# Order of the vector engine's start-up work around token tile 2: the low-part split of the first routed-weight transpose and the layernorm statistics of tile 4

A Trainium2 kernel in raw Bass, reviewed for correctness before it was run.

## The reference

~~~python
import numpy as np
import jax
import jax.numpy as jnp
def _softmax(x, axis=-1):
    return jax.nn.softmax(x, axis=axis)
def _gelu(x):
    return jax.nn.gelu(x, approximate=True)
def _silu(x):
    return jax.nn.silu(x)
def _sigmoid(x):
    return jax.nn.sigmoid(x)
def _layernorm(x, axis=-1, eps=1e-05):
    m = jnp.mean(x, axis=axis, keepdims=True)
    v = jnp.var(x, axis=axis, keepdims=True)
    return (x - m) / jnp.sqrt(v + eps)
def _scatter_add(tgt, idx, src, axis=0):
    return tgt.at[idx].add(src)
def _segment_sum(src, seg, n):
    return jax.ops.segment_sum(src, seg, n)
kernel_name = 'mk_xattn_ffn_d1_seqx_r4_7d979f'
def setup_inputs(seed: int=0):
    np.random.seed(seed)
    _w = jnp.asarray
    def _rec_inputs():
        import jax
        import jax.numpy as jnp
        _rk = jax.random.key(seed)
        x = -0.000125 + 0.9999 * jax.random.normal(jax.random.fold_in(_rk, 1), (2, 512, 1024), jnp.float32)
        _lenS = 512 - jax.random.randint(jax.random.fold_in(_rk, 7), (2,), 0, max(1, 512 // 4) + 1, jnp.int32)
        _lenS2 = 1024 - jax.random.randint(jax.random.fold_in(_rk, 8), (2,), 0, max(1, 1024 // 4) + 1, jnp.int32)
        _ctx_4096P = jax.random.normal(jax.random.fold_in(_rk, 11), (2, 16, 1024), jnp.float32)
        _ctx_4096c = jax.random.dirichlet(jax.random.fold_in(_rk, 511), 0.3 * jnp.ones((16,), jnp.float32), (2, 1024))
        _ctx_4096t = jnp.einsum('bsk,bkd->bsd', _ctx_4096c, _ctx_4096P)
        _ctx_4096t = _ctx_4096t * jax.lax.rsqrt(jnp.mean(jnp.square(_ctx_4096t)) + 1e-12) * 0.953939
        ctx_4096 = -5.72187e-05 + 0.999849 * (_ctx_4096t + 0.3 * jax.random.normal(jax.random.fold_in(_rk, 611), (2, 1024, 1024), jnp.float32))
        return (x, ctx_4096)
    x, ctx_4096 = _rec_inputs()
    def _L0_xattn_setup():
        import jax, jax.numpy as jnp
        import numpy as np
        QMIN = 0.0
        QMAX = 255.0
        def fake_quant(x, scale, zp):
            s = scale.reshape(())
            z = zp.reshape(())
            q = jnp.clip(jnp.round(x / s + z), QMIN, QMAX)
            return (q - z) * s
        key = jax.random.key(seed)
        k1, k2 = jax.random.split(key)
        B, M, K, N = (4, 512, 1024, 1024)
        x1 = jax.random.normal(k1, (B, M, K), dtype=jnp.float32)
        x2 = jax.random.normal(k2, (B, K, N), dtype=jnp.float32)
        x1_scale = jnp.full((1,), 8.0 / 255.0, dtype=jnp.float32)
        x1_zp = jnp.full((1,), 128.0, dtype=jnp.float32)
        x2_scale = jnp.full((1,), 8.0 / 255.0, dtype=jnp.float32)
        x2_zp = jnp.full((1,), 128.0, dtype=jnp.float32)
        return {'x1': x1, 'x2': x2, 'x1_scale': x1_scale, 'x1_zp': x1_zp, 'x2_scale': x2_scale, 'x2_zp': x2_zp}
    _L0_xattn_all = _L0_xattn_setup()
    _L0_xattn_in = {k: v for k, v in _L0_xattn_all.items() if k in ('x1_scale', 'x1_zp', 'x2_scale', 'x2_zp')}
    del _L0_xattn_all
    def _L0_ffn_setup():
        import jax, jax.numpy as jnp
        import numpy as np
        R = 16
        LORA_ALPHA = 16
        SCALING = LORA_ALPHA / R
        key = jax.random.key(seed)
        kx, kr, ka = jax.random.split(key, 3)
        B, S, D, DO, E = (4, 512, 1024, 1024, 8)
        x = jax.random.normal(kx, (B, S, D), dtype=jnp.float32)
        bound_r = 1.0 / np.sqrt(D)
        route_w = jax.random.uniform(kr, (E, D), jnp.float32, -bound_r, bound_r)
        bound_a = 1.0 / np.sqrt(D)
        A = jax.random.uniform(ka, (E, R, D), jnp.float32, -bound_a, bound_a)
        kb = jax.random.fold_in(key, 7)
        Bw = jax.random.normal(kb, (E, DO, R), dtype=jnp.float32) * 0.02
        return {'x': x, 'route_w': route_w, 'A': A, 'Bw': Bw}
    _L0_ffn_all = _L0_ffn_setup()
    _L0_ffn_in = {k: v for k, v in _L0_ffn_all.items() if k in ('route_w', 'A', 'Bw')}
    del _L0_ffn_all
    return {'x': x, 'ctx_4096': ctx_4096, 'L0_xattn_x1_scale': _L0_xattn_in['x1_scale'], 'L0_xattn_x1_zp': _L0_xattn_in['x1_zp'], 'L0_xattn_x2_scale': _L0_xattn_in['x2_scale'], 'L0_xattn_x2_zp': _L0_xattn_in['x2_zp'], 'L0_ffn_route_w': _L0_ffn_in['route_w'], 'L0_ffn_A': _L0_ffn_in['A'], 'L0_ffn_Bw': _L0_ffn_in['Bw']}
def reference(x, ctx_4096, L0_xattn_x1_scale, L0_xattn_x1_zp, L0_xattn_x2_scale, L0_xattn_x2_zp, L0_ffn_route_w, L0_ffn_A, L0_ffn_Bw):
    import jax
    import jax.numpy as jnp
    def _L0_xattn_ref(x1, x2, x1_scale, x1_zp, x2_scale, x2_zp):
        import jax, jax.numpy as jnp
        import numpy as np
        QMIN = 0.0
        QMAX = 255.0
        def fake_quant(x, scale, zp):
            s = scale.reshape(())
            z = zp.reshape(())
            q = jnp.clip(jnp.round(x / s + z), QMIN, QMAX)
            return (q - z) * s
        q1 = fake_quant(x1, x1_scale, x1_zp)
        q2 = fake_quant(x2, x2_scale, x2_zp)
        return jnp.matmul(q1, q2)
    def _L0_ffn_ref(x, route_w, A, Bw):
        import jax, jax.numpy as jnp
        import numpy as np
        R = 16
        LORA_ALPHA = 16
        SCALING = LORA_ALPHA / R
        logits = jnp.einsum('bsd,ed->bse', x, route_w)
        topk_v, topk_idx = jax.lax.top_k(logits, 1)
        E = logits.shape[-1]
        route_weight = jax.nn.one_hot(topk_idx[..., 0], E, dtype=logits.dtype) * topk_v
        h = jnp.einsum('bsd,erd->bser', x, A)
        wh = route_weight[..., None] * h
        out = jnp.einsum('bser,eor->bso', wh, Bw) * SCALING
        return out
    x = x + _L0_xattn_ref(_layernorm(x, axis=-1), ctx_4096, L0_xattn_x1_scale, L0_xattn_x1_zp, L0_xattn_x2_scale, L0_xattn_x2_zp)
    x = x + _L0_ffn_ref(_layernorm(x, axis=-1), L0_ffn_route_w, L0_ffn_A, L0_ffn_Bw)
    return x
_drawn_inputs = setup_inputs
def setup_inputs(seed=0):
    import zlib
    import numpy as np
    out = dict(_drawn_inputs(seed))
    spreads = {}
    factors = {'L0_ffn_route_w': 8.0, 'L0_ffn_A': 8.0, 'L0_ffn_Bw': 8.0}
    for name, (base, spread) in spreads.items():
        noise = np.random.default_rng([zlib.crc32(name.encode()), seed]).standard_normal(out[name].shape)
        drawn = base * np.exp(spread * noise) if base else spread * noise
        out[name] = jnp.asarray(drawn.astype(out[name].dtype))
    for name, factor in factors.items():
        out[name] = (out[name] * factor).astype(out[name].dtype)
    return out
~~~

## The kernel before

This version passed the check below.

~~~python
from contextlib import ExitStack
import concourse.bass as bass
from concourse import mybir
ALU = mybir.AluOpType
ACT = mybir.ActivationFunctionType
F32 = mybir.dt.float32
BF16 = mybir.dt.bfloat16
I16 = mybir.dt.int16
F32R = mybir.dt.float32r
U8 = mybir.dt.uint8
U32 = mybir.dt.uint32
I32 = mybir.dt.int32
P = 128
EPS = 1e-5
QMAX = 255.0
def build(nc, x, ctx_in, given_in, w_in, b_in, out):
    B, S, D = x.shape
    N = ctx_in.shape[2]
    ER = b_in.shape[0]
    T = B * S // P
    K = D // P
    H = 512
    W = w_in.shape[1] // K
    E = W - ER
    R = ER // E
    assert ER == P and N == 2 * H and D == N and T == 8 and K == 8 and B == 2 and E == 8
    x_dram = x.rearrange("b s d -> (b s) d").rearrange("(t p) d -> t p d", p=P)
    out_dram = out.rearrange("b s d -> (b s) d").rearrange("(t p) d -> t p d", p=P)
    ctx_dram = ctx_in.rearrange("b (j c p) n -> b j p c n", p=P, c=2)
    with ExitStack() as stack:
        def sb(name, shape, dt):
            return stack.enter_context(nc.sbuf_tensor(name, shape, dt))
        def bank(name, shape, dt):
            return stack.enter_context(nc.psum_tensor(name, shape, dt))
        def sem(name):
            return stack.enter_context(nc.semaphore(name))
        x_all = sb("x_all", [P, T, D], F32)
        ctx_f = sb("ctx_f", [P, B, K, N], F32)
        ctx_r = sb("ctx_r", [P, 2, N], I16)
        ctx_rp = sb("ctx_rp", [P, 4, N], I16)
        q2 = sb("q2", [P, B * K, N], BF16)
        q1_u8 = sb("q1_u8", [P, 2, D], U8)
        a1 = sb("a1", [P, 2, D], BF16)
        a1T = sb("a1T", [P, 2, K, P], BF16)
        x2 = sb("x2", [P, 3, N], F32)
        x2T = sb("x2T", [P, 2, K, P], F32)
        squares = sb("squares", [P, N], BF16)
        wT = sb("wT", [P, K, W], F32)
        bT = sb("bT", [P, N], F32)
        b_hi = sb("b_hi", [P, N], F32R)
        b_lo = sb("b_lo", [P, N], F32R)
        w_fold = sb("w_fold", [P, 7, W], F32)
        w_sum = sb("w_sum", [P, W], F32)
        lh = sb("lh", [P, 2, W], F32)
        wh = sb("wh", [P, ER], F32)
        whT_hi = sb("whT_hi", [P, P], F32R)
        whT_lo = sb("whT_lo", [P, P], F32R)
        ident = sb("ident", [P, P], F32)
        ident_b = sb("ident_b", [P, P], BF16)
        ones = sb("ones", [P, P], F32)
        expert = sb("expert", [P, ER], F32)
        stats = sb("stats", [P, 12], F32)
        mean_var = sb("mean_var", [P, 2], F32)
        ln1 = sb("ln1", [P, 8, T], F32)
        scale1 = sb("scale1", [P, T], F32)
        shift1 = sb("shift1", [P, T], F32)
        a1_sum = sb("a1_sum", [P, T], F32)
        ln2 = sb("ln2", [P, 8, T], F32)
        top8 = sb("top8", [P, 8], F32)
        top_at = sb("top_at", [P, 8], U32)
        given = sb("given", [P, 4], F32)
        zi_u8 = sb("zi_u8", [P, 1], U8)
        fixed = sb("fixed", [P, 9], F32)
        rest = sb("rest", [P, 3, P], BF16)
        rest_f = sb("rest_f", [P, 2, P], F32)
        flag = sb("flag", [P, 1], I32)
        g_s1, g_z1, g_s2, g_z2 = (given[:, i:i + 1] for i in range(4))
        r_s1, r_s2, zi1, neg_zi1, f1, k_f1, s12, neg_s12z2, neg_s12 = (fixed[:, i:i + 1] for i in range(9))
        MEAN, VAR, INV, ROOT, E1, E2, E3, NSCALE = range(8)
        SUM0, SUM1, NMEAN, SQSUM, VAR2, INV2, COEF, U = range(8)
        p_t1 = bank("p_t1", [P, K * P], BF16)
        p_main = bank("p_main", [P, 2, H], F32)
        p_t2 = bank("p_t2", [P, 2, H], F32)
        p_s2 = bank("p_s2", [P, H], F32)
        p_s3 = bank("p_s3", [P, 2, H], F32)
        p_whT = p_s2[:, 256:256 + P]
        given_landed = sem("given_landed")
        x0_half = sem("x0_half")
        x_in = [sem(f"x_in{i}") for i in range(2)]
        ctx_sem = [sem(f"ctx_in{j}") for j in range(K // 2)]
        w_landed, b_landed = sem("w_landed"), sem("b_landed")
        const_set, const_ready = sem("const_set"), sem("const_ready")
        fixed_ready, rest_ready = sem("fixed_ready"), sem("rest_ready")
        dve_step, pool_step = sem("dve_step"), sem("pool_step")
        inv1_ready, root_ready, ln1_ready = sem("inv1_ready"), sem("root_ready"), sem("ln1_ready")
        q1_ready, a1_ready, t1_done, a1T_ready = sem("q1_ready"), sem("a1_ready"), sem("t1_done"), sem("a1T_ready")
        pool_rounded, q2_ready = sem("pool_rounded"), sem("q2_ready")
        pool_clipped = sem("pool_clipped")
        main_done, x2_ready, t2_done, x2T_ready = sem("main_done"), sem("x2_ready"), sem("t2_done"), sem("x2T_ready")
        mean2_ready, sq_ready = sem("mean2_ready"), sem("sq_ready")
        s2_done, wh_ready, t3_done = sem("s2_done"), sem("wh_ready"), sem("t3_done")
        whT_hi_ready, whT_ready = sem("whT_hi_ready"), sem("whT_ready")
        s3_done, res_ready = sem("s3_done"), sem("res_ready")
        out_stored = [sem(f"out_stored{i}") for i in range(2)]
        last_stored = [sem(f"last_stored{i}") for i in range(4)]
        w_folded = sem("w_folded")
        w_sum_done, w_sum_ready, b_hi_ready, b_lo_ready = sem("w_sum_done"), sem("w_sum_ready"), sem("b_hi_ready"), sem("b_lo_ready")
        block = stack.enter_context(nc.Block())
        POOL_ROUNDS = ((0, 3), (0, 5)) + tuple((1, k) for k in range(K))
        READ_AT = (4, 6) + tuple(K + k + 1 for k in range(K))
        @block.sync
        def _(sp):
            def load_x(t):
                if t >= 2:
                    sp.wait_ge(x_in[t % 2], 16 * (t // 2))
                sp.dma_start(x_all[:, t, :], x_dram[t]).then_inc(x_in[t % 2], 16)
            def load_ctx(b, j):
                if b:
                    sp.wait_ge(ctx_sem[j], 16)
                sp.dma_start(ctx_f[:, b, 2 * j:2 * j + 2, :], ctx_dram[b, j]).then_inc(ctx_sem[j], 16)
            sp.dma_start(x_all[:, 0, 0:H], x_dram[0][:, 0:H]).then_inc(x0_half, 16)
            sp.dma_start(x_all[:, 0, H:D], x_dram[0][:, H:D]).then_inc(x_in[0], 16)
            load_x(1)
            for j in range(3):
                load_ctx(0, j)
            load_x(2)
            load_ctx(0, 3)
            sp.dma_start(wT[:, :, :], w_in.rearrange("p (k w) -> p k w", w=W)).then_inc(w_landed, 16)
            load_x(3)
            sp.dma_start(bT[:, :], b_in).then_inc(b_landed, 16)
            load_x(4)
            for j in range(3):
                load_ctx(1, j)
            load_x(5)
            load_ctx(1, 3)
            load_x(6)
            load_x(7)
            def transpose_a1(t, p):
                sp.wait_ge(a1_ready, t + 1)
                sp.wait_ge(main_done, 2 * t - 2)
                sp.wait_ge(a1T_ready, 16 * t)
                sp.dma_start_transpose(a1T[:, p, :, :], a1[:, p, :]).then_inc(a1T_ready, 16)
            def store(t, p):
                sp.wait_ge(res_ready, 2 * t + 2)
                sp.dma_start(out_dram[bass.ds(t, 1)].rearrange("a p d -> p a d"), x_all[:, bass.ds(t, 1), :]).then_inc(out_stored[p], 16)
            transpose_a1(4, 0)
            store(0, 0)
            transpose_a1(5, 1)
            store(1, 1)
            transpose_a1(6, 0)
            store(2, 0)
            transpose_a1(7, 1)
            store(3, 1)
            store(4, 0)
            store(5, 1)
            for t in range(T - 2, T):
                for h in range(2):
                    sp.wait_ge(res_ready, 2 * t + h + 1)
                    sp.dma_start(out_dram[t][:, H * h:H * h + H], x_all[:, t, H * h:H * h + H]).then_inc(last_stored[2 * (t % 2) + h], 16)
            for h in range(2):
                sp.wait_ge(out_stored[h], 16 * (T // 2 - 1))
            for stored in last_stored:
                sp.wait_ge(stored, 16)
        @block.gpsimd
        def _(pool):
            steps = [0]
            def link(ins):
                steps[0] += 1
                ins.then_inc(pool_step, 1)
                pool.wait_ge(pool_step, steps[0])
            nc.gpsimd.memset(ident_b[:, :], 0.0).then_inc(const_set, 1)
            nc.gpsimd.memset(ident[:, :], 0.0).then_inc(const_set, 1)
            for n, m in enumerate((ident_b, ident)):
                pool.wait_ge(const_set, n + 1)
                nc.gpsimd.affine_select(out=m[:, :], in_=m[:, :], compare_op=ALU.not_equal, fill=1.0, base=0,
                                        pattern=[[-1, P]], channel_multiplier=1).then_inc(const_ready, 1)
            nc.gpsimd.memset(ones[:, :], 1.0).then_inc(const_ready, 1)
            nc.gpsimd.iota(expert[:, :], [[1, E], [0, R]], base=0, channel_multiplier=0,
                           allow_small_or_imprecise_dtypes=True).then_inc(const_ready, 1)
            def ln1_finish(t):
                def col(i):
                    return ln1[:, i, t:t + 1]
                pool.wait_ge(root_ready, t + 1)
                link(nc.gpsimd.tensor_tensor(col(E1), col(ROOT), col(ROOT), ALU.mult))
                link(nc.gpsimd.tensor_tensor(col(E2), col(E1), col(VAR), ALU.mult))
                link(nc.gpsimd.tensor_scalar(col(E3), col(E2), 0.5, -1.5, ALU.mult, ALU.add))
                link(nc.gpsimd.tensor_scalar(col(NSCALE), col(E3), col(ROOT), r_s1, ALU.mult, ALU.mult))
                nc.gpsimd.tensor_scalar(scale1[:, t:t + 1], col(NSCALE), -1.0, 1.0, ALU.mult, ALU.mult)
                nc.gpsimd.tensor_scalar(shift1[:, t:t + 1], col(NSCALE), col(MEAN), g_z1,
                                        ALU.mult, ALU.add).then_inc(ln1_ready, 1)
            def round_ctx(n):
                b, k = POOL_ROUNDS[n]
                pool.wait_ge(ctx_sem[k // 2], 16 * (b + 1))
                if n >= 4:
                    pool.wait_ge(q2_ready, READ_AT[n - 4])
                nc.gpsimd.tensor_scalar(ctx_rp[:, n % 4, :], ctx_f[:, b, k, :], r_s2, g_z2, ALU.mult, ALU.add).then_inc(pool_rounded, 1)
            pool.wait_ge(fixed_ready, 1)
            pool.wait_ge(ln1_ready, 1)
            ln1_finish(1)
            round_ctx(0)
            round_ctx(1)
            ln1_finish(2)
            pool.wait_ge(w_landed, 16)
            link(nc.gpsimd.tensor_tensor(w_fold[:, 0:4, :], wT[:, 0:4, :], wT[:, 4:8, :], ALU.add))
            link(nc.gpsimd.tensor_tensor(w_fold[:, 4:6, :], w_fold[:, 0:2, :], w_fold[:, 2:4, :], ALU.add))
            nc.gpsimd.tensor_tensor(w_fold[:, 6, :], w_fold[:, 4, :], w_fold[:, 5, :], ALU.add).then_inc(w_folded, 1)
            ln1_finish(3)
            for n in range(2, 2 + K):
                round_ctx(n)
                if n == 3:
                    ln1_finish(4)
            ln1_finish(5)
            ln1_finish(6)
            ln1_finish(7)
        @block.scalar
        def _(act):
            def ln1_root(t):
                act.wait_ge(inv1_ready, t + 1)
                nc.scalar.activation(ln1[:, ROOT, bass.ds(t, 1)], ln1[:, INV, bass.ds(t, 1)], ACT.Sqrt).then_inc(root_ready, 1)
            def quantise(t):
                quantise_u8(t)
                centre(t)
            def quantise_u8(t):
                p = t % 2
                act.wait_ge(ln1_ready, t + 1)
                nc.scalar.activation(q1_u8[:, bass.ds(p, 1), :], x_all[:, bass.ds(t, 1), :], ACT.Identity,
                                     scale=scale1[:, bass.ds(t, 1)], bias=shift1[:, bass.ds(t, 1)]).then_inc(q1_ready, 1)
            def centre(t):
                p = t % 2
                act.wait_ge(q1_ready, t + 1)
                nc.scalar.activation(a1[:, bass.ds(p, 1), :], q1_u8[:, bass.ds(p, 1), :], ACT.Identity, bias=neg_zi1,
                                     accum_out=a1_sum[:, bass.ds(t, 1)]).then_inc(a1_ready, 1)
            def copy_a1T(t):
                act.wait_ge(t1_done, t + 1)
                nc.scalar.copy(a1T[:, bass.ds(t % 2, 1), :, :].rearrange("p a k m -> p (a k m)"), p_t1[:, :]).then_inc(a1T_ready, 16)
            def copy_x2T(t, h):
                act.wait_ge(t2_done, 2 * t + h + 1)
                nc.scalar.copy(x2T[:, bass.ds(t % 2, 1), 4 * h:4 * h + 4, :].rearrange("p a k m -> p (a k m)"), p_t2[:, h, :]).then_inc(x2T_ready, 1)
            def square(t, buffer=None):
                act.wait_ge(mean2_ready, t + 1)
                nc.scalar.activation(squares[:, :], x2[:, bass.ds(t if buffer is None else buffer, 1), :].rearrange("p a n -> p (a n)"), ACT.Square,
                                     bias=ln2[:, NMEAN, bass.ds(t, 1)], accum_out=ln2[:, SQSUM, bass.ds(t, 1)]).then_inc(sq_ready, 1)
            def copy_whT(t):
                act.wait_ge(t3_done, t + 1)
                nc.scalar.copy(whT_hi[:, :], p_whT).then_inc(whT_hi_ready, 1)
            act.dma_start(given[:, :], given_in.rearrange("(a b) -> a b", a=1).broadcast_to([P, 4])).then_inc(given_landed, 16)
            ln1_root(0)
            act.wait_ge(fixed_ready, 1)
            quantise(0)
            ln1_root(1)
            copy_a1T(0)
            quantise_u8(1)
            centre(1)
            copy_a1T(1)
            ln1_root(2)
            quantise(2)
            act.wait_ge(main_done, 2)
            copy_a1T(2)
            copy_x2T(0, 0)
            copy_x2T(0, 1)
            ln1_root(3)
            act.wait_ge(b_landed, 16)
            nc.scalar.copy(b_hi[:, :], bT[:, :]).then_inc(b_hi_ready, 1)
            square(0)
            quantise(3)
            ln1_root(4)
            copy_x2T(1, 0)
            copy_x2T(1, 1)
            copy_whT(0)
            act.wait_ge(main_done, 4)
            copy_a1T(3)
            square(1)
            quantise(4)
            def period(t, buffer):
                act.wait_ge(s3_done, 2 * t - 4)
                copy_x2T(t - 1, 0)
                copy_whT(t - 2)
                copy_x2T(t - 1, 1)
                square(t - 1, buffer)
                ln1_root(t + 2)
                quantise(t + 2)
            with act.Fori(3, 6) as t:
                period(t, 1 + t % 2)
            for t in (6, 7):
                act.wait_ge(s3_done, 2 * t - 4)
                copy_x2T(t - 1, 0)
                copy_whT(t - 2)
                copy_x2T(t - 1, 1)
                square(t - 1, 1 + t % 2)
            copy_x2T(7, 0)
            act.wait_ge(sq_ready, 7)
            square(7, 0)
            copy_x2T(7, 1)
            act.wait_ge(s3_done, 12)
            copy_whT(6)
            act.wait_ge(s3_done, 14)
            copy_whT(7)
        @block.vector
        def _(dve):
            class Steps:
                n = 0
            def link(ins):
                Steps.n += 1
                ins.then_inc(dve_step, 1)
                dve.wait_ge(dve_step, Steps.n)
            def mark(ins):
                Steps.n += 1
                ins.then_inc(dve_step, 1)
            def seen():
                dve.wait_ge(dve_step, Steps.n)
            tt, ts, stt = nc.vector.tensor_tensor, nc.vector.tensor_scalar, nc.vector.scalar_tensor_tensor
            dve.wait_ge(given_landed, 16)
            nc.vector.reciprocal(r_s1, g_s1)
            nc.vector.tensor_copy(zi_u8[:, :], g_z1)
            link(tt(s12, g_s1, g_s2, ALU.mult))
            nc.vector.reciprocal(r_s2, g_s2)
            nc.vector.tensor_copy(zi1, zi_u8[:, :])
            link(ts(neg_zi1, zi_u8[:, :], -1.0, None, ALU.mult))
            tt(f1, g_z1, zi1, ALU.subtract)
            stt(out=neg_s12z2, in0=s12, scalar=-1.0, in1=g_z2, op0=ALU.mult, op1=ALU.mult).then_inc(fixed_ready, 1)
            def half_stats(t, h):
                return nc.vector.bn_stats(stats[:, 6 * h:6 * h + 6], x_all[:, bass.ds(t, 1), H * h:H * h + H].rearrange("p a d -> p (a d)"))
            def mean_and_var(t):
                link(nc.vector.bn_aggr(mean_var[:, :], stats[:, :]))
                ts(ln1[:, MEAN, bass.ds(t, 1)], mean_var[:, 0:1], 1.0, None, ALU.mult)
                link(ts(ln1[:, VAR, bass.ds(t, 1)], mean_var[:, 1:2], EPS, None, ALU.add))
                nc.vector.reciprocal(ln1[:, INV, bass.ds(t, 1)], ln1[:, VAR, bass.ds(t, 1)]).then_inc(inv1_ready, 1)
            def ln1_stats(t):
                dve.wait_ge(x_in[t % 2], 16 * (t // 2 + 1))
                half_stats(t, 0)
                link(half_stats(t, 1))
                mean_and_var(t)
            def newton_0():
                def c(i):
                    return ln1[:, i, 0:1]
                dve.wait_ge(root_ready, 1)
                link(tt(c(E1), c(ROOT), c(ROOT), ALU.mult))
                link(tt(c(E2), c(E1), c(VAR), ALU.mult))
                link(ts(c(E3), c(E2), -0.5, 1.5, ALU.mult, ALU.add))
                link(ts(scale1[:, 0:1], c(E3), c(ROOT), r_s1, ALU.mult, ALU.mult))
                link(ts(c(NSCALE), scale1[:, 0:1], -1.0, None, ALU.mult))
                ts(shift1[:, 0:1], c(NSCALE), c(MEAN), g_z1, ALU.mult, ALU.add).then_inc(ln1_ready, 1)
            def round_clip(b, k, r, done):
                link(ts(ctx_r[:, r, :], ctx_f[:, b, k, :], r_s2, g_z2, ALU.mult, ALU.add))
                ts(q2[:, b * K + k, :], ctx_r[:, r, :], QMAX, 0.0, ALU.min, ALU.max).then_inc(done, 1)
            def finish_clip(n):
                b, k = POOL_ROUNDS[n]
                dve.wait_ge(pool_rounded, n + 1)
                ts(q2[:, b * K + k, :], ctx_rp[:, n % 4, :], QMAX, 0.0, ALU.min, ALU.max).then_inc(q2_ready, 1)
            dve.wait_ge(x0_half, 16)
            half_stats(0, 0)
            dve.wait_ge(x_in[0], 16)
            link(half_stats(0, 1))
            mean_and_var(0)
            newton_0()
            ln1_stats(1)
            dve.wait_ge(ctx_sem[0], 16)
            round_clip(0, 0, 0, q2_ready)
            round_clip(0, 1, 1, q2_ready)
            dve.wait_ge(const_ready, 4)
            ts(k_f1, f1, float(D), None, ALU.mult)
            ts(flag[:, :], f1, 0.0, None, ALU.not_equal)
            link(ts(rest_f[:, 0, :], ones[:, :], f1, -1.0, ALU.mult, ALU.mult))
            link(nc.vector.tensor_copy(rest[:, 0, :], rest_f[:, 0, :]))
            link(tt(rest_f[:, 1, :], rest_f[:, 0, :], rest[:, 0, :], ALU.subtract))
            link(nc.vector.tensor_copy(rest[:, 1, :], rest_f[:, 1, :]))
            link(tt(rest_f[:, 0, :], rest_f[:, 1, :], rest[:, 1, :], ALU.subtract))
            nc.vector.tensor_copy(rest[:, 2, :], rest_f[:, 0, :]).then_inc(rest_ready, 1)
            dve.wait_ge(ctx_sem[1], 16)
            dve.wait_ge(q2_ready, 2)
            round_clip(0, 2, 0, q2_ready)
            finish_clip(0)
            dve.wait_ge(ctx_sem[2], 16)
            round_clip(0, 4, 1, q2_ready)
            finish_clip(1)
            ln1_stats(2)
            dve.wait_ge(ctx_sem[3], 16)
            dve.wait_ge(q2_ready, 3)
            round_clip(0, 6, 0, q2_ready)
            dve.wait_ge(q2_ready, 5)
            round_clip(0, 7, 1, q2_ready)
            def col(i, t):
                return ln2[:, i, bass.ds(t, 1)]
            def half(buffer, h):
                return x2[:, bass.ds(buffer, 1), H * h:H * h + H].rearrange("p a d -> p (a d)")
            def join_main(t, h, buffer, product=p_main):
                dve.wait_ge(main_done, 2 * t + h + 1)
                stt(out=half(buffer, h), in0=product[:, h, :], scalar=s12,
                    in1=x_all[:, bass.ds(t, 1), H * h:H * h + H].rearrange("p a d -> p (a d)"), op0=ALU.mult, op1=ALU.add,
                    accum_out=col(SUM0 + h, t)).then_inc(x2_ready, 1)
            def mean2(t):
                dve.wait_ge(x2_ready, 2 * t + 2)
                ts(col(NMEAN, t), col(SUM0, t), col(SUM1, t), -1.0 / N, ALU.add, ALU.mult).then_inc(mean2_ready, 1)
            def offset(t):
                ts(col(U, t), a1_sum[:, bass.ds(t, 1)], k_f1, neg_s12z2, ALU.subtract, ALU.mult)
            def pick(t, p_s2=p_s2):
                dve.wait_ge(sq_ready, t + 1)
                link(ts(col(VAR2, t), col(SQSUM, t), 1.0 / N, EPS, ALU.mult, ALU.add))
                dve.wait_ge(s2_done, t + 1)
                dve.wait_ge(mean2_ready, t + 1)
                link(stt(out=lh[:, 0, :], in0=w_sum[:, :], scalar=col(NMEAN, t), in1=p_s2[:, 0:W], op0=ALU.mult, op1=ALU.add))
                mark(nc.vector.reciprocal(col(INV2, t), col(VAR2, t)))
                link(nc.vector.max(top8[:, :], lh[:, 0, 0:E]))
                mark(ts(col(COEF, t), top8[:, 0:1], col(INV2, t), None, ALU.mult))
                link(nc.vector.max_index(top_at[:, :], top8[:, :], lh[:, 0, 0:E]))
                mark(stt(out=lh[:, 1, E:W], in0=expert[:, :], scalar=top_at[:, 0:1], in1=lh[:, 0, E:W], op0=ALU.is_equal, op1=ALU.mult))
            def weigh(t):
                seen()
                ts(wh[:, :], lh[:, 1, E:W], col(COEF, t), None, ALU.mult).then_inc(wh_ready, 1)
            def split_whT(t):
                dve.wait_ge(whT_hi_ready, t + 1)
                tt(whT_lo[:, :], p_whT, whT_hi[:, :].bitcast(F32), ALU.subtract).then_inc(whT_ready, 1)
            def finish(t, buffer, halves=(0, 1), product=p_s3):
                for h in halves:
                    dve.wait_ge(s3_done, 2 * t + h + 1)
                    stt(out=x_all[:, bass.ds(t, 1), H * h:H * h + H].rearrange("p a d -> p (a d)"), in0=product[:, h, :], scalar=col(U, t),
                        in1=half(buffer, h), op0=ALU.add, op1=ALU.add).then_inc(res_ready, 1)
            join_main(0, 0, 0)
            join_main(0, 1, 0)
            mean2(0)
            offset(0)
            ln1_stats(3)
            dve.wait_ge(w_sum_done, 1)
            nc.vector.tensor_copy(w_sum[:, :], p_s2[:, 0:W]).then_inc(w_sum_ready, 1)
            join_main(1, 0, 1, p_s3)
            join_main(1, 1, 1, p_s3)
            mean2(1)
            offset(1)
            dve.wait_ge(w_sum_ready, 1)
            pick(0)
            weigh(0)
            join_main(2, 0, 2)
            ln1_stats(4)
            split_whT(0)
            dve.wait_ge(b_hi_ready, 1)
            tt(b_lo[:, :], bT[:, :], b_hi[:, :].bitcast(F32), ALU.subtract).then_inc(b_lo_ready, 1)
            join_main(2, 1, 2)
            mean2(2)
            finish_clip(2)
            finish_clip(3)
            finish_clip(4)
            finish_clip(5)
            pick(1)
            weigh(1)
            finish(0, 0)
            def period(t, p, finished, more=True):
                if more and t > 3:
                    half_stats(t + 2, 0)
                split_whT(t - 2)
                if t == 3:
                    finish_clip(6)
                    finish_clip(7)
                    half_stats(5, 0)
                if more:
                    link(half_stats(t + 2, 1))
                    mean_and_var(t + 2)
                offset(t - 1)
                finish(t - 2, finished)
                dve.wait_ge(res_ready, 2 * t - 2)
                join_main(t, 0, p)
                if t == 3:
                    finish_clip(8)
                    finish_clip(9)
                pick(t - 1)
                join_main(t, 1, p)
                weigh(t - 1)
                mean2(t)
            dve.wait_ge(x_in[1], 48)
            period(3, 1, 1)
            dve.wait_ge(x_in[0], 64)
            dve.wait_ge(x_in[1], 64)
            period(4, 2, 2)
            period(5, 1, 1)
            period(6, 2, 2, more=False)
            split_whT(5)
            offset(6)
            join_main(7, 0, 0)
            finish(5, 1)
            join_main(7, 1, 0)
            mean2(7)
            offset(7)
            pick(6)
            weigh(6)
            split_whT(6)
            pick(7, p_main[:, 0, :])
            weigh(7)
            finish(6, 2, (0,))
            split_whT(7)
            finish(6, 2, (1,))
            finish(7, 0, product=p_main)
        @block.tensor
        def _(pe):
            def transpose_a1(t, p):
                pe.wait_ge(a1_ready, t + 1)
                pe.wait_ge(a1T_ready, 16 * t)
                for k in range(K):
                    last = nc.tensor.transpose(p_t1[:, P * k:P * k + P], a1[:, p, P * k:P * k + P], ident_b[:, :])
                last.then_inc(t1_done, 1)
            def product(out, b, p, h, k):
                return nc.tensor.matmul(out[:, h, :], a1T[:, p, k, :], q2[:, bass.ds(b * K + k, 1), H * h:H * h + H].rearrange("p a n -> p (a n)"),
                                        start=(k == 0), stop=(k == K - 1))
            def add_rest(out, b, h):
                with nc.tensor.If(has_rest != 0):
                    for k in range(K):
                        for part in range(3):
                            nc.tensor.matmul(out[:, h, :], rest[:, part, :], q2[:, bass.ds(b * K + k, 1), H * h:H * h + H].rearrange("p a n -> p (a n)"),
                                             start=False, stop=False)
            def main(b, p, h, k0, k1):
                for k in range(k0, k1):
                    if k == K - 1:
                        add_rest(p_main, b, h)
                    last = product(p_main, b, p, h, k)
                if k1 == K:
                    last.then_inc(main_done, 1)
            def transpose_x2(t, p, halves=(0, 1)):
                for h in halves:
                    pe.wait_ge(x2_ready, 2 * t + h + 1)
                    for k in range(4 * h, 4 * h + 4):
                        last = nc.tensor.transpose(p_t2[:, h, P * (k % 4):P * (k % 4) + P], x2[:, p, P * k:P * k + P], ident[:, :])
                    last.then_inc(t2_done, 1)
            def logits_and_h(t, p, p_s2=p_s2, ks=range(K)):
                for k in ks:
                    if k % 4 == 0:
                        pe.wait_ge(x2T_ready, 2 * t + k // 4 + 1)
                    last = nc.tensor.matmul(p_s2[:, 0:W], x2T[:, p, k, :], wT[:, k, :], start=(k == 0), stop=(k == K - 1))
                if k == K - 1:
                    last.then_inc(s2_done, 1)
            def transpose_wh(t):
                pe.wait_ge(wh_ready, t + 1)
                nc.tensor.transpose(p_whT, wh[:, :], ident[:, :]).then_inc(t3_done, 1)
            def lora_out(t, out=p_s3):
                pe.wait_ge(whT_ready, t + 1)
                for h in range(2):
                    n = slice(H * h, H * h + H)
                    nc.tensor.matmul(out[:, h, :], whT_hi[:, :], b_hi[:, n], start=True, stop=False)
                    nc.tensor.matmul(out[:, h, :], whT_hi[:, :], b_lo[:, n], start=False, stop=False)
                    nc.tensor.matmul(out[:, h, :], whT_lo[:, :], b_hi[:, n], start=False, stop=True).then_inc(s3_done, 1)
            pe.wait_ge(const_ready, 4)
            transpose_a1(0, 0)
            pe.wait_ge(a1T_ready, 16)
            for k in range(4):
                pe.wait_ge(q2_ready, k + 1)
                for h in range(2):
                    product(p_main, 0, 0, h, k)
                if k == 1:
                    transpose_a1(1, 1)
            pe.wait_ge(a1T_ready, 32)
            for k in range(4):
                for h in range(2):
                    product(p_s3, 0, 1, h, k)
            pe.wait_ge(rest_ready, 1)
            has_rest = pe.value_load(flag[0:1, 0:1], min_val=0, max_val=1)
            for k in range(4, K):
                pe.wait_ge(q2_ready, k + 1)
                for p, out in enumerate((p_main, p_s3)):
                    for h in range(2):
                        if k == K - 1:
                            add_rest(out, 0, h)
                        last = product(out, 0, p, h, k)
                        if k == K - 1:
                            last.then_inc(main_done, 1)
            transpose_a1(2, 0)
            pe.wait_ge(w_folded, 1)
            nc.tensor.matmul(p_s2[:, 0:W], ones[:, :], w_fold[:, 6, :], start=True, stop=True).then_inc(w_sum_done, 1)
            transpose_x2(0, 0)
            pe.wait_ge(a1T_ready, 48)
            main(0, 0, 0, 0, K)
            pe.wait_ge(w_sum_ready, 1)
            logits_and_h(0, 0)
            pe.wait_ge(x2T_ready, 2)
            transpose_x2(1, 1)
            main(0, 0, 1, 0, 4)
            transpose_a1(3, 1)
            transpose_wh(0)
            main(0, 0, 1, 4, K)
            pe.wait_ge(whT_ready, 1)
            logits_and_h(1, 1)
            pe.wait_ge(b_lo_ready, 1)
            lora_out(0)
            def period(t, p, b, x2_buffer, more=True):
                pe.wait_ge(a1T_ready, 16 * (t + 1))
                pe.wait_ge(x2_ready, 2 * t - 1)
                main(b, p, 0, 0, K - 2)
                if p == 0:
                    pe.wait_ge(q2_ready, 2 * K)
                main(b, p, 0, K - 2, K)
                pe.wait_ge(x2T_ready, 2 * t - 2)
                transpose_x2(t - 1, x2_buffer)
                transpose_wh(t - 2)
                main(b, p, 1, 0, 4)
                pe.wait_ge(res_ready, 2 * t - 4)
                lora_out(t - 2)
                if more:
                    logits_and_h(t - 1, 1 - p)
                main(b, p, 1, 4, K)
            with pe.Fori(0, 2) as i:
                period(2 * i + 3, 1, i, 2)
                pe.wait_ge(q2_ready, 2 * K - 2)
                period(2 * i + 4, 0, 1, 1)
            period(7, 1, 1, 2, more=False)
            pe.wait_ge(x2T_ready, 14)
            transpose_x2(7, 0, (0,))
            logits_and_h(6, 0)
            transpose_x2(7, 0, (1,))
            logits_and_h(7, 1, p_main[:, 0, :], range(4))
            transpose_wh(6)
            logits_and_h(7, 1, p_main[:, 0, :], range(4, K))
            pe.wait_ge(res_ready, 12)
            lora_out(6)
            transpose_wh(7)
            lora_out(7, p_main)
def kernel(**inputs):
    import numpy as _np
    import concourse.bacc as _bacc
    from concourse import mybir as _mybir
    from concourse.bass_utils import run_bass_kernel_spmd as _run
    a = {k: _np.asarray(v) for k, v in inputs.items()}
    experts, rank, d = a["L0_ffn_A"].shape
    k = d // 128
    w = _np.concatenate([a["L0_ffn_route_w"].T, a["L0_ffn_A"].reshape(experts * rank, d).T], axis=1)
    arrays = {
        "x": a["x"],
        "ctx": a["ctx_4096"],
        "given": _np.concatenate([a["L0_xattn_x1_scale"], a["L0_xattn_x1_zp"], a["L0_xattn_x2_scale"], a["L0_xattn_x2_zp"]]),
        "down": w.reshape(k, 128, w.shape[1]).transpose(1, 0, 2).reshape(128, k * w.shape[1]),
        "up": a["L0_ffn_Bw"].transpose(0, 2, 1).reshape(experts * rank, -1),
    }
    arrays = {f"in_{n}_dram": _np.ascontiguousarray(v) for n, v in arrays.items()}
    nc = _bacc.Bacc("TRN2", target_bir_lowering=False, num_devices=1)
    args = [nc.dram_tensor(n, v.shape, _mybir.dt.from_np(v.dtype), kind="ExternalInput").ap() for n, v in arrays.items()]
    args.append(nc.dram_tensor("out_0_dram", (2, 512, 1024), _mybir.dt.from_np(_np.dtype("float32")), kind="ExternalOutput").ap())
    build(nc, *args)
    return _run(nc, [arrays], core_ids=[0]).results[0]["out_0_dram"]
~~~

## The change

The kernel quantises a layernormed `x`, multiplies it by a quantised context, then adds a top-1-routed LoRA output, with five engines pipelined by hand-placed semaphores. In the start-up section the vector engine now forms `whT_lo` for tile 0 directly after joining the first half of tile 2, and takes the layernorm statistics of tile 4 afterwards. The tensor engine holds `logits_and_h(1, 1)` and `lora_out(0)` until `whT_ready`, so the earlier split is meant to release it sooner. The arithmetic is unchanged.

~~~diff
--- before.py
+++ after.py
@@ -429,10 +429,10 @@
             dve.wait_ge(w_sum_ready, 1)
             pick(0)
             weigh(0)
             join_main(2, 0, 2)
+            split_whT(0)
             ln1_stats(4)
-            split_whT(0)
             dve.wait_ge(b_hi_ready, 1)
             tt(b_lo[:, :], bT[:, :], b_hi[:, :].bitcast(F32), ALU.subtract).then_inc(b_lo_ready, 1)
             join_main(2, 1, 2)
             mean2(2)
~~~

## The check

The check is the build for the chip, then a run in the instruction-level simulator with its race detector on. The run must end, and the outputs must be finite and agree with the reference within bounds. The ways it can end:

A. it passes
B. a data race: two accesses to the same memory (SBUF, PSUM or DRAM) that nothing orders, a PSUM bank conflict among them
C. a semaphore race: a wait that different increments can meet, or an increment or clear that is not ordered with a wait and can change what the wait sees
D. deadlock or hang: instructions wait on each other for ever, whether the build finds the cycle, the simulator stops, or the run times out
E. NaN or inf turns up in an output or on the way
F. wrong values: finite, but they differ from the reference by more than the check allows
G. a read of memory that was never written or still holds another tile's data, or an access out of bounds
H. the build refuses the kernel: no space, an operand or instruction that the hardware rules do not allow, or a check of the builder such as low-precision accumulation
I. the chip stops the program with an error

## The review, before the run

The edit only moves `split_whT(0)` ahead of `ln1_stats(4)` in the vector stream. No operand, shape, dtype or semaphore count changes. The question is what each moved call waits for, and what the other engines need from the call that is now later.

**What `split_whT(0)` needs.** It runs `dve.wait_ge(whT_hi_ready, t + 1)`, so it needs `whT_hi_ready` at 1. Only `copy_whT` on the scalar engine increments that semaphore. The first such call is `copy_whT(0)`, which waits for `t3_done` at 1.

**The tensor side.** `transpose_wh(0)` needs `wh_ready` at 1, which `weigh(0)` gives before the moved line. It also comes after these:
- `main(0, 0, 0, 0, K)`, which brings `main_done` to 5 and satisfies `join_main(2, 0, 2)`.
- `transpose_x2(1, 1)`, which needs `x2T_ready` at 2 and `x2_ready` at 4. Both are met.
- `transpose_a1(3, 1)`, which needs `a1_ready` at 4 from `quantise(3)`. That rests on `ln1_finish(3)` and `ln1_stats(3)`, both earlier.

So `t3_done` reaches 1 without the moved work.

**The scalar side.** This is the place that deserves the least trust. The scalar program order is:

`square(0)`, `quantise(3)`, `ln1_root(4)`, `copy_x2T(1, 0)`, `copy_x2T(1, 1)`, `copy_whT(0)`.

`ln1_root(4)` runs `act.wait_ge(inv1_ready, t + 1)`, which needs `inv1_ready` at 5. The only increment is the reciprocal at the end of `mean_and_var`. Before the moved point the vector engine has run:
- `mean_and_var(0)`, count 1
- `ln1_stats(1)`, count 2
- `ln1_stats(2)`, count 3
- `ln1_stats(3)`, count 4

The fifth increment belongs to `ln1_stats(4)`, which now comes after `split_whT(0)`.

**The cycle.** The vector engine stands at `whT_hi_ready >= 1` with the value 0. The scalar engine stands at `inv1_ready >= 5` with the value 4. The scalar engine would have to pass `ln1_root(4)` to reach `copy_whT(0)`. The vector engine would have to pass `split_whT(0)` to reach `ln1_stats(4)`. Each stream issues in program order, and no other engine touches either semaphore. Nothing can break the wait.

The old order had no such cycle. `ln1_stats(4)` waited only for `x_in[0]` at 48, which is a load, and raised `inv1_ready` to 5 before the split.

**The rest stalls behind it.**
- The tensor engine stops at `pe.wait_ge(whT_ready, 1)`.
- GpSimd stops in `ln1_finish(4)` at `root_ready` 5.
- The sync engine stops in `transpose_a1(4, 0)` at `a1_ready` 5.

**Checked and found safe**
- Loads: `load_x(4)` waits only for earlier loads, so no DMA joins the cycle.
- `stats` and `mean_var`: only vector instructions use them, and the split touches neither.
- `p_whT`, `whT_hi` and `whT_lo`: the split still waits for the copy, and the tensor engine's next write to `p_s2` still waits for `whT_ready`.
- The `dve_step` count is taken as the stream is written and `split_whT` adds no link, so its values stay consistent.
- Numerics and initialisation are as in the passing version up to the stall. Nothing before that point changed, so no earlier race or bad read is introduced.
- Every instruction is unchanged, so operand legality is too.

**Chances:** A 2%, B 1%, C 1%, D 94%, E 0.5%, F 0.5%, G 0.5%, H 0.5%, I 0%.

Forecast: D

## The result

The version deadlocked.

~~~text
DeadlockException: Deadlock detected!
simulate(): machine quiescent with 27 timeline(s) still parked — deadlock:
  core 0 I-1172: parked on SemWait { wait: SyncWait { sync_type: semaphore, id: 136, ant_name: Some("whT_ready"), wait_mode: sem_ge_imm, wait_value: Some(1), wait_reg: None }, receive_overhead_ns: 12 }
  core 0 I-187: parked on SemWait { wait: SyncWait { sync_type: semaphore, id: 117, ant_name: Some("root_ready"), wait_mode: sem_ge_imm, wait_value: Some(5), wait_reg: None }, receive_overhead_ns: 35 }
  core 0 I-189: parked on DeviceAcquire { device: Engine { engine: Pool, component: WAIT_STAGE }, role: OTHER, parts: DeviceParts { mask: 65535, mode: 0 } }
  core 0 I-191: parked on DeviceAcquire { device: Engine { engine: Pool, component: WAIT_STAGE }, role: OTHER, parts: DeviceParts { mask: 65535, mode: 0 } }
  core 0 I-193: parked on DeviceAcquire { device: Engine { engine: Pool, component: WAIT_STAGE }, role: OTHER, parts: DeviceParts { mask: 65535, mode: 0 } }
  core 0 I-195: parked on DeviceAcquire { device: Engine { engine: Pool, component: WAIT_STAGE }, role: OTHER, parts: DeviceParts { mask: 65535, mode: 0 } }
  core 0 I-196: parked on DeviceAcquire { device: Engine { engine: Pool, component: WAIT_STAGE }, role: OTHER, parts: DeviceParts { mask: 65535, mode: 0 } }
  core 0 I-198: parked on DeviceAcquire { device: Engine { engine: Pool, component: WAIT_STAGE }, role: OTHER, parts: DeviceParts { mask: 65535, mode: 0 } }
  core 0 I-292: parked on SemWait { wait: SyncWait { sync_type: semaphore, id: 116, ant_name: Some("inv1_ready"), wait_mode: sem_ge_imm, wait_value: Some(5), wait_reg: None }, receive_overhead_ns: 8 }
  core 0 I-294: parked on DeviceAcquire { device: Engine { engine: Activation, component: WAIT_STAGE }, role: OTHER, parts: DeviceParts { mask: 65535, mode: 0 } }
  core 0 I-296: parked on DeviceAcquire { device: Engine { engine: Activation, component: WAIT_STAGE }, role: OTHER, parts: DeviceParts { mask: 65535, mode: 0 } }
  core 0 I-298: parked on DeviceAcquire { device: Engine { engine: Activation, component: WAIT_STAGE }, role: OTHER, parts: DeviceParts { mask: 65535, mode: 0 } }
  core 0 I-300: parked on DeviceAcquire { device: Engine { engine: Activation, component: WAIT_STAGE }, role: OTHER, parts: DeviceParts { mask: 65535, mode: 0 } }
  core 0 I-594: parked on SemWait { wait: SyncWait { sync_type: semaphore, id: 135, ant_name: Some("whT_hi_ready"), wait_mode: sem_ge_imm, wait_value: Some(1), wait_reg: None }, receive_overhead_ns: 7 }
[cut]
~~~

## The repair

A later version passed the same check. Against the failing version:

~~~diff
--- before.py
+++ after.py
@@ -426,12 +426,12 @@
             join_main(1, 1, 1, p_s3)
             mean2(1)
             offset(1)
+            ln1_stats(4)
             dve.wait_ge(w_sum_ready, 1)
             pick(0)
             weigh(0)
             join_main(2, 0, 2)
             split_whT(0)
-            ln1_stats(4)
             dve.wait_ge(b_hi_ready, 1)
             tt(b_lo[:, :], bT[:, :], b_hi[:, :].bitcast(F32), ALU.subtract).then_inc(b_lo_ready, 1)
             join_main(2, 1, 2)
@@ -454,7 +454,6 @@
                 if more:
                     link(half_stats(t + 2, 1))
                     mean_and_var(t + 2)
-                offset(t - 1)
                 finish(t - 2, finished)
                 dve.wait_ge(res_ready, 2 * t - 2)
                 join_main(t, 0, p)
@@ -465,6 +464,7 @@
                 join_main(t, 1, p)
                 weigh(t - 1)
                 mean2(t)
+                offset(t - 1)
             dve.wait_ge(x_in[1], 48)
             period(3, 1, 1)
             dve.wait_ge(x_in[0], 64)
~~~

## Which parts matter

Each of these was run through the same check:

- the repair without its part at lines 457 to 457 (from `offset(t - 1)`) of the failing version: passed the check
- only the part of the repair at lines 429 to 429 (from `dve.wait_ge(w_sum_ready, 1)`) of the failing version: failed with a data race ("RaceCondition: Single-core race (core 0) / WRITE(ln1) without proper synchronization with prior op READ(ln1) which is Pool instruction #42, but this WRITE is only synchronized with Pool instructions through #34. / Prior Instruction I-196 :  PL TensorScalarPtr out=[dt.float32@shift1_set+4:[[8, 128], [1, 1]]] in=[dt.float32@ln1_set+60:[[64, 128], [1, 1]], dt.float32@ln1_set+4:[[64, 128], [1, 1]], dt.float32@given_set+1:[[4, 128], [1, 1]]] op0=AluOpType.mult reverse0=False op1=AluOpType.add reverse1=False apply_transpose=False is_tensor_scalar_addr=False is")
- the repair without its part at lines 434 to 434 (from `ln1_stats(4)`) of the failing version: failed with a data race ("RaceCondition: Single-core race (core 0) / WRITE(ln1) without proper synchronization with prior op READ(ln1) which is Pool instruction #42, but this WRITE is only synchronized with Pool instructions through #34. / Prior Instruction I-196 :  PL TensorScalarPtr out=[dt.float32@shift1_set+4:[[8, 128], [1, 1]]] in=[dt.float32@ln1_set+60:[[64, 128], [1, 1]], dt.float32@ln1_set+4:[[64, 128], [1, 1]], dt.float32@given_set+1:[[4, 128], [1, 1]]] op0=AluOpType.mult reverse0=False op1=AluOpType.add reverse1=False apply_transpose=False is_tensor_scalar_addr=False is")
- the repair without its part at lines 468 to 468 (from `dve.wait_ge(x_in[1], 48)`) of the failing version: read memory that it had not written, or went out of bounds ("RuntimeError: Attempt to read data for sbuf tensor ln2 (id: 37) accessed memory that's uninitialized")
- only the part of the repair at lines 434 to 434 (from `ln1_stats(4)`) of the failing version: deadlocked, as before
- only the part of the repair at lines 457 to 457 (from `offset(t - 1)`) of the failing version: deadlocked, as before

## Why

**Cause.** The fault is the new order on the vector engine:

`split_whT(0)`
`ln1_stats(4)`

Code order on the two engines matters:

- Scalar stream: `ln1_root(4)`, `copy_x2T(1, 0)`, `copy_x2T(1, 1)`, `copy_whT(0)`. The increment of `whT_hi_ready` comes after the wait on `inv1_ready`.
- Vector stream: `split_whT(0)`, then `ln1_stats(4)`. The increment of `inv1_ready` now comes after the wait on `whT_hi_ready`.

**Counts.** `ln1_root(4)` runs `act.wait_ge(inv1_ready, t + 1)`, so it needs 5. The only increment is the reciprocal in `mean_and_var`. Before the moved lines it has run for tiles 0, 1, 2 and 3, which gives 4.

`split_whT(0)` runs `dve.wait_ge(whT_hi_ready, t + 1)`, so it needs 1. Only `copy_whT` increments that semaphore, and its first call has not been reached, so it holds 0.

The scalar engine therefore waits for a fifth increment that the vector engine issues later. The vector engine waits for a first increment that the scalar engine issues later. In the old order `ln1_stats(4)` waited for no other engine, just for a load and the vector engine's own steps, and it raised `inv1_ready` before the split.

**The message.** Four parked waits match this:

- `inv1_ready` 5 can only be `ln1_root(4)`.
- `whT_hi_ready` 1 can only be `split_whT(0)`.
- `root_ready` 5 is GpSimd in `ln1_finish(4)`, which `ln1_root(4)` feeds.
- `whT_ready` 1 is the tensor engine before `logits_and_h(1, 1)`, which `split_whT(0)` feeds.

The last two are consequences of the cycle. The `WAIT_STAGE` entries shown for Pool and Activation sit on engines with such a parked wait.

**The repair.** Two lines matter: `ln1_stats(4)` inserted before `dve.wait_ge(w_sum_ready, 1)`, and its removal from below `split_whT(0)`. The insertion gives the fifth increment before the vector engine waits for `whT_hi_ready`. The earlier split is kept. This is a cure, because the circular order is gone.

The partial runs separate the two lines:

- Removal alone deadlocks again. The next increment of `inv1_ready` is then the one for tile 5 in `period(3, 1, 1)`, which still stands behind `split_whT(0)`.
- Insertion alone fails with a data race, since `ln1_stats(4)` then runs twice. The race names a Pool read of `ln1_set+4` and `ln1_set+60`. With `ln1` shaped `[P, 8, T]` and T = 8, these are `MEAN` and `NSCALE` of tile 4, read by the `shift1` step of `ln1_finish(4)`. The second call rewrites tile 4's `MEAN`, `VAR` and `INV` with nothing ordering it after that read.
- Keeping everything except the removal gives the same race.

**The `offset(t - 1)` lines.** Their move within `period` has nothing to do with the deadlock. Dropping the call from its old place alone still deadlocks. The repair without that drop, so with `offset(t - 1)` in both places, passes. Without the re-insertion the call is gone from `period`, `U` is never written for tiles 2 to 5, and `finish` reads it. That is the uninitialised `ln2` error.

**Not settled.** The two `ln1_stats(4)` lines alone, with `offset` left untouched, were not run. The nearest run adds only a second `offset` call that recomputes the same value. The dump is cut, so the remaining parked entries, any sync-engine ones included, are not seen.

## On a chip

It would very likely hang on a chip as well, because the cycle lies in the program order of two in-order streams and no timing can break it. This rests on the code and on the Trainium skill's page "Debugging Trainium Hangs", which gives an unsatisfiable set of semaphore waits as a usual cause of a kernel-level hang, seen as an execution timeout. No chip run is shown.

## The review in hindsight

The review was right, in both the cause and the letter. The deciding step was to write out the scalar engine's order, `ln1_root(4)` before `copy_whT(0)`, and then to count `inv1_ready`: "The fifth increment belongs to `ln1_stats(4)`, which now comes after `split_whT(0)`." That turned a change that looks like a harmless reordering of independent work into two waits with numbers, 5 against 4 and 1 against 0. Both waits, with their targets 5 and 1, appear in the tool's message; the held values 4 and 0 come from the count.

It also traced that `wh_ready` and `t3_done` do reach 1. This showed that the tensor engine was not the blocker, and it fixed the cycle to two engines. Its predicted stalls on `whT_ready` and `root_ready` appear in the dump as well. The predicted stop of the sync engine cannot be confirmed from the lines shown.

No real flaw stands out.

## What to carry to other kernels

When a call moves within one engine's stream, list every semaphore that the overtaken calls increment. Then check whether the producer of the moved call's wait has to pass one of those semaphores first, in its own program order. Two calls with no shared data can still be ordered through a third instruction on another engine, here `ln1_root(4)` standing before `copy_whT(0)`. When a call is moved as a repair, move it whole: leaving both copies of `ln1_stats(4)` raced with a reader on another engine, and leaving none deadlocked.
